# Attention layer: order of the first propagation step's matmuls on the tensor engine, and where the layer-norm statistics are taken on the vector engine

A Trainium2 kernel in raw Bass, reviewed for correctness before it was run.

## The reference

~~~python
import numpy as np
import jax
import jax.numpy as jnp
def _softmax(x, axis=-1):
    return jax.nn.softmax(x, axis=axis)
def _gelu(x):
    return jax.nn.gelu(x, approximate=True)
def _silu(x):
    return jax.nn.silu(x)
def _sigmoid(x):
    return jax.nn.sigmoid(x)
def _layernorm(x, axis=-1, eps=1e-05):
    m = jnp.mean(x, axis=axis, keepdims=True)
    v = jnp.var(x, axis=axis, keepdims=True)
    return (x - m) / jnp.sqrt(v + eps)
def _scatter_add(tgt, idx, src, axis=0):
    return tgt.at[idx].add(src)
def _segment_sum(src, seg, n):
    return jax.ops.segment_sum(src, seg, n)
kernel_name = 'mk_adj_resnorm_d4_adj_r2_6f4469'
def setup_inputs(seed: int=0):
    np.random.seed(seed)
    _w = jnp.asarray
    def _rec_inputs():
        import jax
        import jax.numpy as jnp
        _gk = jax.random.key(seed)
        x = -0.0005146 + 1 * jax.random.normal(jax.random.fold_in(_gk, 1), (8, 1024, 128), jnp.float32)
        _a = jax.random.bernoulli(jax.random.fold_in(_gk, 2), 0.015625, (8, 1024, 1024))
        adj = _a.astype(jnp.int32)
        return (x, adj)
    x, adj = _rec_inputs()
    def _L0_gnn_setup():
        import jax, jax.numpy as jnp
        import numpy as np
        B, N, C, OUT, S = (4, 1024, 128, 128, 25)
        DENSITY = 0.008
        key = jax.random.key(seed)
        kA, kX, kW = jax.random.split(key, 3)
        A = jax.random.bernoulli(kA, DENSITY, (B, N, N)).astype(jnp.int32)
        X = jax.random.normal(kX, (B, N, C), dtype=jnp.float32)
        W = jax.random.normal(kW, (2 * C, OUT), dtype=jnp.float32) * np.float32(1.0 / np.sqrt(2 * C))
        b = jnp.zeros((OUT,), dtype=jnp.float32)
        return {'A': A, 'X': X, 'W': W, 'b': b}
    _L0_gnn_all = _L0_gnn_setup()
    _L0_gnn_in = {k: v for k, v in _L0_gnn_all.items() if k in ('W', 'b')}
    del _L0_gnn_all
    def _L1_gnn_setup():
        import jax, jax.numpy as jnp
        import numpy as np
        ALPHA = 0.2
        SCALE_ATT = 1.0
        NEG_MASK = -9000000000000000.0
        key = jax.random.key(seed)
        k1, k2, k3, k4 = jax.random.split(key, 4)
        B, N, Din, Dout = (32, 512, 128, 128)
        h = jax.random.normal(k1, (B, N, Din), dtype=jnp.float32)
        adj = jax.random.randint(k2, (B, N, N), 0, 2, dtype=jnp.int32)
        W = jax.random.normal(k3, (Dout, Din), dtype=jnp.float32) * (1.0 / np.sqrt(Din))
        b = jnp.zeros((Dout,), dtype=jnp.float32)
        a = jax.random.normal(k4, (2 * Dout,), dtype=jnp.float32) * 0.1
        return {'h': h, 'adj': adj, 'W': W, 'b': b, 'a': a}
    _L1_gnn_all = _L1_gnn_setup()
    _L1_gnn_in = {k: v for k, v in _L1_gnn_all.items() if k in ('W', 'b', 'a')}
    del _L1_gnn_all
    def _L2_gnn_setup():
        import jax, jax.numpy as jnp
        import numpy as np
        ALPHA = 0.2
        NEG_BIG = -9000000000000000.0
        key = jax.random.key(seed)
        k1, k2, k3, k4 = jax.random.split(key, 4)
        B, N, Fin, Fout = (16, 512, 128, 128)
        h = jax.random.normal(k1, (B, N, Fin), dtype=jnp.float32)
        adj = jax.random.randint(k2, (B, N, N), 0, 2, dtype=jnp.int32)
        def xavier(k, shape, gain=1.414):
            fan_in, fan_out = (shape[0], shape[1])
            bound = gain * np.sqrt(6.0 / (fan_in + fan_out))
            return jax.random.uniform(k, shape, jnp.float32, -bound, bound)
        W = xavier(k3, (Fin, Fout))
        a = xavier(k4, (2 * Fout, 1))
        return {'h': h, 'adj': adj, 'W': W, 'a': a}
    _L2_gnn_all = _L2_gnn_setup()
    _L2_gnn_in = {k: v for k, v in _L2_gnn_all.items() if k in ('W', 'a')}
    del _L2_gnn_all
    def _L3_gnn_setup():
        import jax, jax.numpy as jnp
        import numpy as np
        B, N, H = (64, 512, 128)
        NEG = -1000.0
        key = jax.random.key(seed)
        k = jax.random.split(key, 6)
        s = 1.0 / np.sqrt(H).astype(np.float32)
        return {'inputs': jax.random.normal(k[0], (B, N, H), dtype=jnp.float32), 'dep_adjs': jax.random.randint(k[1], (B, N, N), 0, 2, dtype=jnp.int32), 'att_W': jax.random.normal(k[2], (H, H), dtype=jnp.float32) * s, 'W0': jax.random.normal(k[3], (H, H), dtype=jnp.float32) * s, 'b0': jnp.zeros((H,), dtype=jnp.float32), 'W1': jax.random.normal(k[4], (H, H), dtype=jnp.float32) * s, 'b1': jnp.zeros((H,), dtype=jnp.float32)}
    _L3_gnn_all = _L3_gnn_setup()
    _L3_gnn_in = {k: v for k, v in _L3_gnn_all.items() if k in ('att_W', 'W0', 'b0', 'W1', 'b1')}
    del _L3_gnn_all
    return {'x': x, 'adj': adj, 'L0_gnn_W': _L0_gnn_in['W'], 'L0_gnn_b': _L0_gnn_in['b'], 'L1_gnn_W': _L1_gnn_in['W'], 'L1_gnn_b': _L1_gnn_in['b'], 'L1_gnn_a': _L1_gnn_in['a'], 'L2_gnn_W': _L2_gnn_in['W'], 'L2_gnn_a': _L2_gnn_in['a'], 'L3_gnn_att_W': _L3_gnn_in['att_W'], 'L3_gnn_W0': _L3_gnn_in['W0'], 'L3_gnn_b0': _L3_gnn_in['b0'], 'L3_gnn_W1': _L3_gnn_in['W1'], 'L3_gnn_b1': _L3_gnn_in['b1']}
def reference(x, adj, L0_gnn_W, L0_gnn_b, L1_gnn_W, L1_gnn_b, L1_gnn_a, L2_gnn_W, L2_gnn_a, L3_gnn_att_W, L3_gnn_W0, L3_gnn_b0, L3_gnn_W1, L3_gnn_b1):
    import jax
    import jax.numpy as jnp
    def _L0_gnn_ref(A, X, W, b):
        import jax, jax.numpy as jnp
        import numpy as np
        B, N, C, OUT, S = (4, 1024, 128, 128, 25)
        DENSITY = 0.008
        mask = A != 0
        neg_inf = jnp.float32(-jnp.inf)
        pri = -jnp.arange(N, dtype=jnp.float32)
        scores = jnp.where(mask, pri, neg_inf)
        vals, idx = jax.lax.top_k(scores, S)
        valid = vals > neg_inf
        feats = jax.vmap(lambda x, i: x[i])(X, idx)
        feats = jnp.where(valid[..., None], feats, neg_inf)
        agg = feats.max(axis=2)
        degree = mask.sum(axis=-1)
        agg = jnp.where((degree <= S)[..., None], jnp.maximum(agg, 0.0), agg)
        h = jnp.concatenate([X, agg], axis=-1)
        out = jax.nn.relu(jnp.einsum('bnf,fo->bno', h, W) + b)
        return out
    def _L1_gnn_ref(h, adj, W, b, a):
        import jax, jax.numpy as jnp
        import numpy as np
        ALPHA = 0.2
        SCALE_ATT = 1.0
        NEG_MASK = -9000000000000000.0
        z = jnp.einsum('bnd,od->bno', h, W) + b
        Dout = z.shape[-1]
        a1, a2 = (a[:Dout], a[Dout:])
        s1 = jnp.einsum('bnd,d->bn', z, a1)
        s2 = jnp.einsum('bnd,d->bn', z, a2)
        e = jax.nn.leaky_relu(s1[:, :, None] + s2[:, None, :], negative_slope=ALPHA)
        e = jnp.where(adj > 0, e, NEG_MASK) * SCALE_ATT
        attention = jax.nn.softmax(e, axis=-1)
        h_prime = jnp.einsum('bij,bjd->bid', attention, z)
        return jax.nn.elu(h_prime)
    def _L2_gnn_ref(h, adj, W, a):
        import jax, jax.numpy as jnp
        import numpy as np
        ALPHA = 0.2
        NEG_BIG = -9000000000000000.0
        Fout = W.shape[1]
        Wh = jnp.einsum('bnf,fo->bno', h, W)
        a1, a2 = (a[:Fout, 0], a[Fout:, 0])
        f1 = Wh @ a1
        f2 = Wh @ a2
        e = jax.nn.leaky_relu(f1[:, :, None] + f2[:, None, :], negative_slope=ALPHA)
        attention = jnp.where(adj > 0, e, jnp.float32(NEG_BIG))
        attention = jax.nn.softmax(attention, axis=2)
        h_prime = jnp.einsum('bij,bjo->bio', attention, Wh)
        return jax.nn.elu(h_prime)
    def _L3_gnn_ref(inputs, dep_adjs, att_W, W0, b0, W1, b1):
        import jax, jax.numpy as jnp
        import numpy as np
        B, N, H = (64, 512, 128)
        NEG = -1000.0
        mask = jnp.where(dep_adjs == 1, 0.0, NEG).astype(inputs.dtype)
        q = jnp.einsum('bnh,hk->bnk', inputs, att_W)
        score = jnp.einsum('bnk,bmk->bnm', q, inputs) / jnp.sqrt(jnp.asarray(H, inputs.dtype))
        att_adjs = jax.nn.softmax(score + mask, axis=-1)
        x = inputs
        for W, b in ((W0, b0), (W1, b1)):
            xw = jnp.einsum('bnh,hk->bnk', x, W) + b
            x = jnp.tanh(jnp.einsum('bnm,bmk->bnk', att_adjs, xw))
        return x
    x = _layernorm(x + _L0_gnn_ref(adj, x, L0_gnn_W, L0_gnn_b), axis=-1)
    x = _layernorm(x + _L1_gnn_ref(x, adj, L1_gnn_W, L1_gnn_b, L1_gnn_a), axis=-1)
    x = _layernorm(x + _L2_gnn_ref(x, adj, L2_gnn_W, L2_gnn_a), axis=-1)
    x = _layernorm(x + _L3_gnn_ref(x, adj, L3_gnn_att_W, L3_gnn_W0, L3_gnn_b0, L3_gnn_W1, L3_gnn_b1), axis=-1)
    return x
_drawn_inputs = setup_inputs
def setup_inputs(seed=0):
    import zlib
    import numpy as np
    out = dict(_drawn_inputs(seed))
    spreads = {'L0_gnn_b': (0.0, 0.1),
     'L1_gnn_b': (0.0, 0.1),
     'L3_gnn_b0': (0.0, 0.1),
     'L3_gnn_b1': (0.0, 0.1)}
    factors = {}
    for name, (base, spread) in spreads.items():
        noise = np.random.default_rng([zlib.crc32(name.encode()), seed]).standard_normal(out[name].shape)
        drawn = base * np.exp(spread * noise) if base else spread * noise
        out[name] = jnp.asarray(drawn.astype(out[name].dtype))
    for name, factor in factors.items():
        out[name] = (out[name] * factor).astype(out[name].dtype)
    return out
~~~

## The kernel before

This version passed the check below.

Parts that the change does not touch are left out, as marked.

~~~python
import concourse.bass as bass
from concourse import mybir
from contextlib import ExitStack
F32 = mybir.dt.float32
BF16 = mybir.dt.bfloat16
F16 = mybir.dt.float16
I32 = mybir.dt.int32
U32 = mybir.dt.uint32
U8 = mybir.dt.uint8
ALU = mybir.AluOpType
ACT = mybir.ActivationFunctionType
AX = mybir.AxisListType
P = 128
SAMPLES = 25
NEG_SLOPE = 0.2
EPS = 1e-5
GROUP = 4
TOP = 32
PARTS = 3
HALF = 4
RING = 4
LOWEST = -3.0e38
CHOSEN = (2, 3)
PICK = 4
PICKS = -(-SAMPLES // PICK)
RSQRT_GUESS = float(0x5f3759df)
class Signal:
    def __init__(self, ctx, nc, name, per, unit=1, ahead=0):
        self.sem = ctx.enter_context(nc.semaphore(name))
# ... lines 30 to 32 left out
    def raised_by(self, instruction):
        return instruction.then_inc(self.sem, self.unit)
class Steps:
    def __init__(self, eng):
        self.settle = eng.drain
    def done(self, instruction):
        pass
    def link(self, instruction):
        self.settle()
FEED = {0: (1, 2), 1: (1, 3), 2: (2, 0), 3: (2, 1)}
SIDE = {"layer 0": [("keys", 1, 1)],
# ... lines 44 to 53 left out
def build_graph_layers(nc, x, adj, w0, b0, w1, b1, a1, w2, a2, watt, w3a, b3a, w3b, b3b, out):
    B, N, C = x.shape
    T = N // P
    PAIRS = T // 2
    G = N // GROUP
    GP = P // GROUP
    LOOPED = B - 2
# ... lines 61 to 65 left out
    with ExitStack() as ctx:
        def sb(name, shape, dt=F32):
            return ctx.enter_context(nc.sbuf_tensor(name, shape, dt))
        def ps(name, shape, dt=F32):
            return ctx.enter_context(nc.psum_tensor(name, shape, dt))
# ... lines 71 to 173 left out
        x_split = ctx.enter_context(nc.semaphore("x_split"))
# ... lines 175 to 182 left out
        weights = ctx.enter_context(nc.semaphore("weights"))
        consts = ctx.enter_context(nc.semaphore("consts"))
        reps_ready = ctx.enter_context(nc.semaphore("reps_ready"))
        setup_psum = ctx.enter_context(nc.semaphore("setup_psum"))
        setup_done = ctx.enter_context(nc.semaphore("setup_done"))
# ... lines 188 to 198 left out
        gathers_begun = ctx.enter_context(nc.semaphore("gathers_begun"))
# ... lines 200 to 239 left out
        N_CONST = 8 + GROUP
# ... lines 241 to 249 left out
        WEIGHTS_IN = 16 * len(loads)
        @block.sync
        def _(sp):
# ... lines 253 to 256 left out
            def load_x(b, slot):
                if not (isinstance(b, int) and b < 2):
                    sp.wait_ge(out_stored.sem, out_stored.at(b - 1, 0))
                sp.dma_start(xs[slot][:, :, :], x_tiles[b]).then_inc(x_loaded[slot].sem, 16)
            def graph(b, slot, in_loop):
                if exists(b, 1, B, in_loop):
# ... lines 263 to 323 left out
        def _(act):
# ... lines 325 to 355 left out
            def norm_half(b, slot, layer):
                act.wait_ge(norm_scale.sem, norm_scale.at(b, layer + 1))
                for t in range(T // 2, T):
                    if layer == 3 and t == T - 1:
                        act.wait_ge(x_normed.sem, x_normed.at(b, 4))
                    last = nc.scalar.activation(xs[slot][:, t, :], xs[slot][:, t, :], ACT.Identity,
                                                scale=rstd[:, t:t + 1], bias=offset[:, t:t + 1])
                x_normed2.raised_by(last)
            def take_xw(b, step, src):
                for h in range(2):
                    tiles = slice(HALF * h, HALF * h + HALF)
                    act.wait_ge(xw_psum.sem, xw_psum.at(b, 2 * step + h + 1))
                    xw_ready.raised_by(nc.scalar.copy(values[:, tiles, 0:C], src[:, tiles, :]))
            def gat(b, slot, layer, in_loop):
                l = layer - 1
# ... lines 371 to 373 left out
                nc.scalar.activation(col_gain[:, :], col_gap[:, :], ACT.Exp, scale=NEG_SLOPE - 1.0,
                                     bias=col_shift[:, 0:1])
                row_gain_ready.raised_by(nc.scalar.activation(row_gain[:, :], low, ACT.Exp, scale=1.0 - NEG_SLOPE,
                                                              bias=row_shift[:, 0:1]))
                value_gain_ready.raised_by(nc.scalar.activation(
                    values[:, :, C:C + 1].rearrange("p t a -> p (t a)"), col_gap[:, :], ACT.Exp))
                act.wait_ge(sum_psum.sem, sum_psum.at(b, layer))
                sum_ready.raised_by(nc.scalar.copy(value_sum[:, 0:C], side[0:1, 512:512 + C]))
                act.wait_ge(value_gain_ready.sem, value_gain_ready.at(b, layer))
                for t in range(T):
                    if t % HALF == 0:
                        act.wait_ge(z_psum.sem, z_psum.at(b, 2 * l + t // HALF + 1))
                    last = nc.scalar.activation(values[:, t, 0:C], high_t[:, t, :], ACT.Copy,
                                                scale=values[:, t, C:C + 1])
                z_ready.raised_by(last)
                feed(b, slot, layer, 0, in_loop)
# ... lines 390 to 399 left out
            def graph(b, slot, in_loop):
# ... lines 401 to 403 left out
                for h in range(2):
                    act.wait_ge(pooled_turned.sem, pooled_turned.at(b, h + 1))
                    pooled_t_ready.raised_by(nc.scalar.copy(pooled_t[:, halves[h]], high[:, halves[h]]))
                feed(b, slot, 0, 0, in_loop)
                feed(b, slot, 0, 1, in_loop)
# ... lines 409 to 415 left out
                for t in range(T + 2):
                    if t < T:
                        act.wait_ge(row_max.sem, row_max.at(b, t + 1))
                        if t >= 3:
                            act.wait_ge(att_turned.sem, att_turned.at(b, t - 2))
                        att_exp.raised_by(nc.scalar.activation(work[:, t % 3, :], (low, high)[t % 2], ACT.Exp,
                                                               bias=neg_max[:, t:t + 1]))
                    if t >= 2:
                        act.wait_ge(att_turned.sem, att_turned.at(b, t - 1))
                        att_t_ready.raised_by(nc.scalar.copy(probs_t[:, :, (t - 2) * P:(t - 1) * P], side_t))
                if exists(b, 2, B, in_loop):
                    narrow(b + 2, slot, FEED[2][1], True)
                for h in range(2):
                    act.wait_ge(att_heads.sem, att_heads.at(b, h + 1))
                    att_tanh.raised_by(nc.scalar.activation(xt[:, halves[h]], low[:, halves[h]], ACT.Tanh))
                take_xw(b, 1, high_t)
                feed(b, slot, 3, 0, in_loop)
                act.wait_ge(att_tanh.sem, att_tanh.at(b, 2))
                act.wait_ge(xw_ready.sem, xw_ready.at(b, 4))
                for h in range(2):
                    tiles = slice(HALF * h, HALF * h + HALF)
                    act.wait_ge(att_heads.sem, att_heads.at(b, 2 + h + 1))
                    att_tanh.raised_by(nc.scalar.activation(head[:, tiles, :], low_t[:, tiles, :], ACT.Tanh))
                feed(b, slot, 3, 1, in_loop)
                norm_half(b, slot, 3)
# ... lines 441 to 480 left out
            for b in range(LOOPED, B):
                graph(b, b % 2, False)
        @block.tensor
        def _(pe):
            def turn_adj(b, slot, t):
# ... lines 486 to 488 left out
                for j in range(T):
                    last = nc.tensor.transpose(turn[:, j, :], adj_bf[:, t % 2, j * P:(j + 1) * P], ident_bf[:, :])
                adj_turned.raised_by(last)
            def pack(b, slot, pair):
                if not (isinstance(b, int) and b == 0 and pair == 0):
                    pe.wait_ge(packed_read.sem, packed_read.at(b, pair))
                for t in (2 * pair, 2 * pair + 1):
                    pe.wait_ge(adj_t_ready.sem, adj_t_ready.at(b, t + 1))
                    for j in range(T):
                        last = nc.tensor.matmul(packed[:, t % 2, j * GP:(j + 1) * GP],
                                                adj_t[slot][:, j, t * P:(t + 1) * P], pack_w[:, :],
                                                start=True, stop=True)
# ... lines 501 to 509 left out
            def add_bias(dst, i):
                for h in range(2):
                    nc.tensor.matmul(dst[:, HALF * h:HALF * h + HALF, :], ones_bf[:, :],
                                     bias_parts[:, i, :, :].to_broadcast([PARTS, HALF, P]),
                                     start=True, stop=False, skip_group_check=True)
            def project(dst, w, tiles, biased):
                for t in tiles:
                    last = nc.tensor.matmul(dst[:, t, :], xt[:, t * P:(t + 1) * P], w, start=not biased,
                                            stop=True, skip_group_check=True)
                return last
            def turn_x(b, slot, layer):
                for h in range(2):
                    if layer:
                        half_normed = (x_normed, x_normed2)[h]
                        pe.wait_ge(half_normed.sem, half_normed.at(b, layer))
                    for t in range(HALF * h, HALF * h + HALF):
                        last = nc.tensor.transpose(low[:, t * P:(t + 1) * P], xs[slot][:, t, :], ident[:, :])
                    x_turned.raised_by(last)
            def gat(b, slot, layer, in_loop):
# ... lines 529 to 531 left out
                for h in range(2):
                    pe.wait_ge(xt_ready.sem, xt_ready.at(b, 2 * layer + h + 1))
                    last = nc.tensor.matmul(high[:, halves[h]], gat_srow[l][:, 1, :], xt[:, halves[h]],
                                            start=True, stop=True)
                col_row_psum.raised_by(last)
                for half in halves:
                    last = nc.tensor.matmul(low[:, half], gat_srow[l][:, 0, :], xt[:, half], start=True, stop=True)
                row_psum.raised_by(last)
                for t in range(T):
                    last = nc.tensor.matmul(side[:, 2 * t:2 * t + 2], xt[:, t * P:(t + 1) * P],
                                            gat_srow[l][:, :, 0], start=True, stop=True)
                cols_psum.raised_by(last)
                for h in range(2):
                    last = nc.tensor.matmul(side[0:1, 512:512 + C], x_sum[:, h:h + 1], w[:, :], start=(h == 0),
                                            stop=(l == 1 and h == 1))
                if l == 0:
                    last = nc.tensor.matmul(side[0:1, 512:512 + C], n_nodes[:, :], b1_row[:, :], start=False,
                                            stop=True)
                sum_psum.raised_by(last)
                pe.wait_ge(col_row_read.sem, col_row_read.at(b, layer))
                if l == 0:
                    add_bias(high_t, 1)
                z_psum.raised_by(project(high_t, w[:, :], range(HALF), l == 0))
                z_psum.raised_by(project(high_t, w[:, :], range(HALF, T), l == 0))
                pe.wait_ge(row_gain_ready.sem, row_gain_ready.at(b, layer))
                pe.wait_ge(sum_ready.sem, sum_ready.at(b, layer))
                for t in range(T):
                    if t == HALF:
                        pe.wait_ge(z_ready.sem, z_ready.at(b, layer))
                    nc.tensor.matmul(heads[:, t, 0:C + 1], iso_row[:, t * P:(t + 1) * P], value_sum[:, :],
                                     start=(t % 2 == 0), stop=False, skip_group_check=True)
                for j in range(T):
                    pe.wait_ge(gat_probs.sem, gat_probs.at(b, l * T + j + 1))
                    for t in range(T):
                        last = nc.tensor.matmul(heads[:, t, 0:C + 1], probs_t[:, j, t * P:(t + 1) * P],
                                                values[:, j, :], start=False, stop=(j == T - 1),
                                                skip_group_check=True)
                        if j == T - 1 and t % 2 == 1:
                            gat_heads.raised_by(last)
                feed(b, slot, layer, in_loop)
            def graph(b, slot, in_loop):
# ... lines 573 to 577 left out
                for t in range(T):
                    last = nc.tensor.transpose(side[0:1, t * P:(t + 1) * P], isolated[slot][:, t:t + 1],
                                               ident[:, :])
                iso_turned.raised_by(last)
                pe.wait_ge(xt_ready.sem, xt_ready.at(b, 2))
                add_bias(low_t, 0)
                project(low_t, w0_sb[:, 0, :], range(T), True)
                for h in range(2):
                    tiles = range(4 * h, 4 * h + 4)
                    pe.wait_ge(rows_pooled.sem, rows_pooled.at(b, 4 * h + 4))
                    for t in tiles:
                        last = nc.tensor.transpose(high[:, t * P:(t + 1) * P], pooled[:, t, :], ident[:, :])
                    pooled_turned.raised_by(last)
                    pe.wait_ge(pooled_t_ready.sem, pooled_t_ready.at(b, h + 1))
                    for t in tiles:
                        last = nc.tensor.matmul(low_t[:, t, :], pooled_t[:, t * P:(t + 1) * P], w0_sb[:, 1, :],
                                                start=False, stop=True, skip_group_check=True)
                    sage_psum.raised_by(last)
                feed(b, slot, 0, in_loop)
                pe.wait_ge(iso_ready.sem, iso_ready.at(b, 1))
                gat(b, slot, 1, in_loop)
                gat(b, slot, 2, in_loop)
                turn_x(b, slot, 3)
                for h in range(2):
                    pe.wait_ge(xt_ready.sem, xt_ready.at(b, 6 + h + 1))
                    last = nc.tensor.matmul(high[:, halves[h]], watt_sb[:, :], xt[:, halves[h]], start=True,
                                            stop=True)
                q_psum.raised_by(last)
                add_bias(low_t, 2)
                for h in range(2):
                    xw_psum.raised_by(project(low_t, w3_sb[0][:, :], range(HALF * h, HALF * h + HALF), True))
                pe.wait_ge(q_ready.sem, q_ready.at(b, 1))
                pe.wait_ge(xw_ready.sem, xw_ready.at(b, 2))
                for t in range(T + 2):
                    if t < T:
                        if t >= 2:
                            pe.wait_ge(att_exp.sem, att_exp.at(b, t - 1))
                        for half in halves:
                            last = nc.tensor.matmul((low, high)[t % 2][:, half], queries[:, t * P:(t + 1) * P],
                                                    xt[:, half], start=True, stop=True)
                        logits_psum.raised_by(last)
                    if t >= 2:
                        pe.wait_ge(diag_ready.sem, diag_ready.at(b, t - 1))
                        if t >= 3:
                            pe.wait_ge(att_t_ready.sem, att_t_ready.at(b, t - 2))
                        for m in range(T):
                            last = nc.tensor.matmul(side_t[:, m, :], work[:, (t - 2) % 3, m * P:(m + 1) * P],
                                                    recip_diag[:, t % 2, :], start=True, stop=True)
                        att_turned.raised_by(last)
                pe.wait_ge(att_t_ready.sem, att_t_ready.at(b, T))
                for h in range(2):
                    for m in range(T):
                        last = nc.tensor.matmul(low[:, halves[h]], values[:, m, 0:C], probs_t[:, m, halves[h]],
                                                start=(m == 0), stop=(m == T - 1))
                    att_heads.raised_by(last)
                add_bias(high_t, 3)
                for h in range(2):
                    pe.wait_ge(att_tanh.sem, att_tanh.at(b, h + 1))
                    xw_psum.raised_by(project(high_t, w3_sb[1][:, :], range(HALF * h, HALF * h + HALF), True))
                pe.wait_ge(xw_ready.sem, xw_ready.at(b, 4))
                for t in range(T):
                    for m in range(T):
                        last = nc.tensor.matmul(low_t[:, t, :], probs_t[:, m, t * P:(t + 1) * P], values[:, m, 0:C],
                                                start=(m == 0), stop=(m == T - 1))
                    if t % HALF == HALF - 1:
                        att_heads.raised_by(last)
                feed(b, slot, 3, in_loop)
            pe.wait_ge(consts, N_CONST)
            pe.wait_ge(setup_done, 1)
            for pair in range(3):
                feed_pair(0, 0, pair)
            pe.wait_ge(weights, WEIGHTS_IN)
            pe.wait_ge(reps_ready, 1)
            for l in range(2):
                nc.tensor.transpose(side[:, l * P:(l + 1) * P], gat_w[l][:, :], ident[:, :])
            for h in range(2):
                last = nc.tensor.matmul(side[:, 256:257], b1_rep, gat_a[0][:, h:h + 1],
                                        start=(h == 0), stop=(h == 1))
            last.then_inc(setup_psum, 1)
            pe.wait_ge(setup_done, 2)
            for l in range(2):
                w = gat_w[0] if l == 0 else gat_wt[1]
                for h in range(2):
                    last = nc.tensor.matmul(high[:, (2 * l + h) * P:(2 * l + h + 1) * P], w[:, :],
                                            gat_arep[l][:, h, :], start=True, stop=True)
            last.then_inc(setup_psum, 1)
            pe.wait_ge(setup_done, 3)
            def pick_rows(i):
                def spread_ids(g):
                    if i or g >= 2:
                        pe.wait_ge(ids_ready.sem, ids_ready.at(i, g - 1))
                    for k in range(PICK * g, min(PICK * g + PICK, SAMPLES)):
                        last = nc.tensor.matmul(id_psum[(i + g) % 2][:, k % PICK * P:(k % PICK + 1) * P],
                                                list_h[:, k:k + 1].to_broadcast([P, P]), ident_h[:, :],
                                                start=True, stop=True)
# ... lines 673 to 676 left out
                for g in range(PICKS):
# ... lines 678 to 681 left out
                    for j in range(T):
                        for part in range(PARTS):
                            last = nc.tensor.matmul(picked[(i + g) % 2][:, 0:w], x_parts[part][:, j * P:(j + 1) * P],
                                                    one_hot[(i + g) % 2][j][:, 0:w],
                                                    start=(j == 0 and part == 0),
# ... lines 687 to 690 left out
                pe.wait_ge(best_ready.sem, best_ready.at(i, 1))
                best_turned.raised_by(nc.tensor.transpose(side[:, 0:P], best_t, ident[:, :]))
            feed_pair(0, 0, 3)
            pe.wait_ge(x_split, 1)
# ... lines 695 to 704 left out
        def _(dve):
            steps = Steps(dve)
            done, settle, link = steps.done, steps.settle, steps.link
            def bc(ap, shape):
                return ap.to_broadcast(shape)
            def top_32(dst, src):
                for k in range(0, TOP, 8):
                    if k:
                        for i in range(2):
                            done(nc.vector.match_replace(out=src[i], in_to_replace=dst[:, i, k - 8:k],
                                                         in_values=src[i], imm_value=0.0))
                        settle()
                    for i in range(2):
                        done(nc.vector.max(dst[:, i, k:k + 8], src[i]))
                    settle()
            def find_keys(b, slot, pair):
# ... lines 721 to 726 left out
                for i in range(2):
                    done(nc.vector.scalar_tensor_tensor(out=keys[:, i, :], in0=packed[:, i, :], scalar=0.0,
                                                        in1=group_key[:, :], op0=ALU.is_gt, op1=ALU.mult))
                settle()
# ... lines 731 to 733 left out
            def find_members(b, slot, pair):
                two = slice(2 * pair, 2 * pair + 2)
                link(nc.vector.tensor_copy(top_int[:, :, :], top_keys[:, :, :]))
                done(nc.vector.tensor_scalar(top_base[:, :, :], top_int[:, :, :], GROUP, 2,
                                             ALU.logical_shift_right, ALU.logical_shift_left))
                for bit in range(GROUP):
                    done(nc.vector.tensor_scalar(top_bit[:, bit, :, :], top_int[:, :, :], bit, 1,
                                                 ALU.logical_shift_right, ALU.bitwise_and))
                settle()
                for bit in range(GROUP):
                    done(nc.vector.scalar_tensor_tensor(out=members[:, :, bit, :], in0=top_base[:, :, :],
                                                        scalar=float(bit), in1=top_bit[:, bit, :, :],
                                                        op0=ALU.subtract, op1=ALU.mult))
# ... lines 747 to 749 left out
                link(nc.vector.scalar_tensor_tensor(out=missing[:, :, :], in0=first, scalar=0.0,
                                                    in1=bc(top_members[:, :, 0:1], [P, 2, SAMPLES]),
                                                    op0=ALU.is_equal, op1=ALU.mult))
                link(nc.vector.tensor_tensor(row_f[:, :, :], missing[:, :, :], first, ALU.add))
                link(nc.vector.tensor_scalar(row_f[:, :, :], row_f[:, :, :], -1.0, float(N), ALU.mult, ALU.add))
                rows_ready.raised_by(nc.vector.tensor_scalar(rows[:, two, :], row_f[:, :, :], float(N - 1),
                                                             row_base[:, 0:1], ALU.min, ALU.add))
                if pair == PAIRS - 1:
                    dve.wait_ge(rows_ready.sem, rows_ready.at(b, PAIRS))
                    link(nc.vector.tensor_scalar(row_base[:, :], row_base[:, :], float(N), None, ALU.add))
            def pool_tile(b, slot, t):
                ring = rows_gathered[t % RING]
                skipped = sum(c % RING == t % RING and not (isinstance(b, int) and b == 0 and c > t)
                              for c in CHOSEN)
                dve.wait_ge(ring.sem, ring.at(b, (t // RING + 1 - skipped) * SAMPLES))
                if t == 0 and not (isinstance(b, int) and b == 0):
                    dve.wait_ge(pooled_turned.sem, pooled_turned.at(b, 0))
                link(nc.vector.tensor_reduce(
                    pooled[:, t, :], gathered[:, t % RING, :].rearrange("p (k c) -> p c k", k=SAMPLES), AX.X, ALU.max))
                rows_pooled.raised_by(nc.vector.tensor_scalar(
                    pooled[:, t, :], pooled[:, t, :], connected[slot][:, t:t + 1], pool_floor[slot][:, t:t + 1],
                    ALU.mult, ALU.max))
            def side_work(b, slot, place, in_loop):
                stages = {"keys": find_keys, "members": find_members, "pool": pool_tile}
                for stage, ahead, i in SIDE[place]:
                    if exists(b, ahead, B, in_loop):
                        stages[stage](b + ahead, (slot + ahead) % 2, i)
            def layer_norm(slot):
                for t in range(T):
                    done(nc.vector.bn_stats(stats[:, t, :], xs[slot][:, t, :]))
                settle()
                for t in range(T):
                    done(nc.vector.bn_aggr(moments[:, t, :], stats[:, t, :]))
                settle()
                link(nc.vector.tensor_scalar(spread[:, :], moments[:, :, 1], EPS, None, ALU.add))
                link(nc.vector.tensor_scalar(guess[:, :], spread[:, :].bitcast(I32), 1, None,
                                             ALU.logical_shift_right))
                link(nc.vector.tensor_scalar(rstd[:, :].bitcast(I32), guess[:, :], -1.0, RSQRT_GUESS,
                                             ALU.mult, ALU.add))
                for _ in range(3):
                    link(nc.vector.tensor_tensor(error[:, :], rstd[:, :], rstd[:, :], ALU.mult))
                    link(nc.vector.scalar_tensor_tensor(out=error[:, :], in0=error[:, :], scalar=-0.5,
                                                        in1=spread[:, :], op0=ALU.mult, op1=ALU.mult))
                    link(nc.vector.scalar_tensor_tensor(out=rstd[:, :], in0=error[:, :], scalar=1.5,
                                                        in1=rstd[:, :], op0=ALU.add, op1=ALU.mult))
                norm_scale.raised_by(nc.vector.scalar_tensor_tensor(
                    out=offset[:, :], in0=moments[:, :, 0], scalar=-1.0, in1=rstd[:, :],
                    op0=ALU.mult, op1=ALU.mult))
                for t in range(T // 2):
                    last = nc.vector.tensor_scalar(xs[slot][:, t, :], xs[slot][:, t, :], moments[:, t, 0:1],
                                                   rstd[:, t:t + 1], ALU.subtract, ALU.mult)
                x_normed.raised_by(last)
            def gat(b, slot, layer, in_loop):
                side_work(b, slot, f"gat {layer}", in_loop)
                l = layer - 1
                dve.wait_ge(col_row_psum.sem, col_row_psum.at(b, layer))
                col_row_read.raised_by(nc.vector.tensor_reduce(top_score[:, 1:2], high, AX.X, ALU.max))
                dve.wait_ge(row_psum.sem, row_psum.at(b, layer))
                link(nc.vector.tensor_reduce(top_score[:, 0:1], low, AX.X, ALU.max))
                link(nc.vector.tensor_scalar(neg_top[:, :], top_score[:, 1:2], -1.0, neg_score_bias[:, l:l + 1],
                                             ALU.mult, ALU.add))
                dve.wait_ge(cols_psum.sem, cols_psum.at(b, layer))
                cols = side[:, 0:2 * T].rearrange("p (t h) -> p h t", h=2)
                done(nc.vector.tensor_scalar(col_gap[:, :], cols[:, 1, :], score_bias[:, l:l + 1], neg_top[:, 0:1],
                                             ALU.add, ALU.add))
                link(nc.vector.tensor_scalar(crest[:, :], top_score[:, 0:1], neg_top[:, 0:1], 0.0,
                                             ALU.subtract, ALU.max))
                nc.vector.tensor_scalar(row_shift[:, :], crest[:, :], neg_top[:, 0:1], NEG_SLOPE - 1.0,
                                        ALU.add, ALU.mult)
                shifts_ready.raised_by(nc.vector.tensor_scalar(col_shift[:, :], crest[:, :], NEG_SLOPE - 1.0, None,
                                                               ALU.mult))
                dve.wait_ge(row_gain_ready.sem, row_gain_ready.at(b, layer))
                for j in range(T):
                    gat_probs.raised_by(nc.vector.scalar_tensor_tensor(
                        out=probs_t[:, j, :], in0=row_gain[:, :], scalar=col_gain[:, j:j + 1],
                        in1=adj_t[slot][:, j, :], op0=ALU.max, op1=ALU.mult))
                side_work(b, slot, f"gat {layer} heads", in_loop)
                for t in range(0, T, 2):
                    dve.wait_ge(gat_heads.sem, gat_heads.at(b, (l * T + t) // 2 + 1))
                    gat_recip.raised_by(nc.vector.reciprocal(recip[:, t:t + 2], heads[:, t:t + 2, C]))
                for h in range(2):
                    tiles = slice(4 * h, 4 * h + 4)
                    dve.wait_ge(elu_ready.sem, elu_ready.at(b, 2 * l + h + 1))
                    link(nc.vector.scalar_tensor_tensor(out=xs[slot][:, tiles, :], in0=relu_part[:, tiles, :],
                                                        scalar=-1.0, in1=xs[slot][:, tiles, :],
                                                        op0=ALU.add, op1=ALU.add))
                    link(nc.vector.scalar_tensor_tensor(out=xs[slot][:, tiles, :], in0=exp_part[:, tiles, :],
                                                        scalar=1.0, in1=xs[slot][:, tiles, :],
                                                        op0=ALU.min, op1=ALU.add))
                layer_norm(slot)
            def graph(b, slot, in_loop):
                flat = xs[slot][:, :, :].rearrange("p t c -> p (t c)")
                side_work(b, slot, "layer 0", in_loop)
                for h in range(2):
                    dve.wait_ge(sage_psum.sem, sage_psum.at(b, h + 1))
                    link(nc.vector.scalar_tensor_tensor(out=flat[:, halves[h]], in0=low[:, halves[h]], scalar=0.0,
                                                        in1=flat[:, halves[h]], op0=ALU.max, op1=ALU.add))
                layer_norm(slot)
                gat(b, slot, 1, in_loop)
                gat(b, slot, 2, in_loop)
                side_work(b, slot, "attention", in_loop)
                for t in range(T + 1):
                    if t < T:
                        dve.wait_ge(logits_psum.sem, logits_psum.at(b, t + 1))
                        row_max.raised_by(nc.vector.tensor_reduce(neg_max[:, t:t + 1], (low, high)[t % 2], AX.X,
                                                                  ALU.max, negate=True))
                    if t >= 1:
                        dve.wait_ge(att_exp.sem, att_exp.at(b, t))
                        att_masked.raised_by(nc.vector.scalar_tensor_tensor(
                            out=work[:, (t - 1) % 3, :], in0=adj_u8[slot][:, t - 1, :],
                            scalar=isolated[slot][:, t - 1:t], in1=work[:, (t - 1) % 3, :],
                            op0=ALU.add, op1=ALU.mult, accum_out=row_sum[:, t - 1:t]))
                        settle()
                        link(nc.vector.reciprocal(recip[:, t - 1:t], row_sum[:, t - 1:t]))
                        if t >= 3:
                            dve.wait_ge(att_turned.sem, att_turned.at(b, t - 2))
                        diag_ready.raised_by(nc.vector.tensor_scalar(
                            recip_diag[:, (t + 1) % 2, :], ident[:, :], recip[:, t - 1:t], None, ALU.mult))
                side_work(b, slot, "steps", in_loop)
                for h in range(2):
                    dve.wait_ge(att_tanh.sem, att_tanh.at(b, 2 + h + 1))
                    link(nc.vector.tensor_tensor(
                        flat[:, halves[h]], flat[:, halves[h]],
                        head[:, HALF * h:HALF * h + HALF, :].rearrange("p t c -> p (t c)"), ALU.add))
                layer_norm(slot)
                side_work(b, slot, "end", in_loop)
            x_normed.raised_by(nc.vector.memset(row_base[:, :], 0.0))
            dve.wait_ge(consts, N_CONST)
            settle()
            dve.wait_ge(setup_done, 1)
            for pair in range(2):
                find_keys(0, 0, pair)
                find_members(0, 0, pair)
            dve.wait_ge(weights, WEIGHTS_IN)
            for l in range(2):
                for h in range(2):
                    nc.vector.tensor_copy(gat_arep[l][:, h, :], bc(gat_a[l][:, h:h + 1], [P, P]))
            nc.vector.tensor_copy(b1_rep, bc(b1_col[:, 0:1], [P, P])).then_inc(reps_ready, 1)
            nc.vector.memset(ones_bf[:, :], 1.0)
            for k in range(PARTS):
                link(nc.vector.tensor_copy(bias_part, bias_in[:, :, :, :] if k == 0 else bias_rest))
                link(nc.vector.tensor_tensor(bias_rest, bias_in[:, :, :, :] if k == 0 else bias_rest, bias_part,
                                             ALU.subtract))
                if k == 0:
                    last = nc.vector.tensor_scalar(bias_parts[:, :, :, :], bias_part, ident[0:PARTS, 0:1], None,
                                                   ALU.mult)
                else:
                    last = nc.vector.scalar_tensor_tensor(
                        out=bias_parts[:, :, :, :], in0=bias_part, scalar=ident[0:PARTS, k:k + 1],
                        in1=bias_parts[:, :, :, :], op0=ALU.mult, op1=ALU.add)
                settle()
            def make_one_hot(i, g):
# ... lines 902 to 938 left out
            dve.wait_ge(x_loaded[0].sem, x_loaded[0].at(0, 2))
            x_flat = xs[0][:, :, :].rearrange("p t c -> p (t c)")
            for part in range(PARTS):
                rest = x_rest if part else x_flat
# ... lines 943 to 957 left out
_INS = ['x', 'adj', 'L0_gnn_W', 'L0_gnn_b', 'L1_gnn_W', 'L1_gnn_b', 'L1_gnn_a', 'L2_gnn_W', 'L2_gnn_a',
        'L3_gnn_att_W', 'L3_gnn_W0', 'L3_gnn_b0', 'L3_gnn_W1', 'L3_gnn_b1']
def kernel(**inputs):
# ... lines 961 to 966 left out
    for name in _INS:
        a = _np.ascontiguousarray(inputs[name])
        arrays[f"in_{name}_dram"] = a
        args.append(nc.dram_tensor(f"in_{name}_dram", a.shape, _mybir.dt.from_np(a.dtype), kind="ExternalInput").ap())
    out = nc.dram_tensor("out_0_dram", inputs["x"].shape, _mybir.dt.float32, kind="ExternalOutput").ap()
    build_graph_layers(nc, *args, out)
    r = _run(nc, [arrays], core_ids=[0])
    return r.results[0]["out_0_dram"]
~~~

## The change

The tensor engine idles at the end of the attention loop while the last row tiles pass through exp, masking and transposition. The change fills those gaps with the first half of the first propagation step, whose transposed probabilities are already complete, two source tiles per late trip and the rest right after the loop. On the vector engine, the `bn_stats` of each half of the nodes now follow directly after that half's residual add. They therefore run while the other half is still being produced, and `layer_norm` starts at the aggregation.

~~~diff
--- before.py
+++ after.py
@@ -607,30 +607,36 @@
                 for h in range(2):
                     xw_psum.raised_by(project(low_t, w3_sb[0][:, :], range(HALF * h, HALF * h + HALF), True))
                 pe.wait_ge(q_ready.sem, q_ready.at(b, 1))
                 pe.wait_ge(xw_ready.sem, xw_ready.at(b, 2))
+                def first_step(h, tiles):
+                    for m in tiles:
+                        last = nc.tensor.matmul(low[:, halves[h]], values[:, m, 0:C], probs_t[:, m, halves[h]],
+                                                start=(m == 0), stop=(m == T - 1))
+                    return last
                 for t in range(T + 2):
                     if t < T:
                         if t >= 2:
                             pe.wait_ge(att_exp.sem, att_exp.at(b, t - 1))
                         for half in halves:
                             last = nc.tensor.matmul((low, high)[t % 2][:, half], queries[:, t * P:(t + 1) * P],
                                                     xt[:, half], start=True, stop=True)
                         logits_psum.raised_by(last)
+                    if t == T:
+                        pe.wait_ge(att_exp.sem, att_exp.at(b, T - 1))
+                    if t >= T:
+                        first_step(0, range(2 * (t - T), 2 * (t - T) + 2))
                     if t >= 2:
                         pe.wait_ge(diag_ready.sem, diag_ready.at(b, t - 1))
                         if t >= 3:
                             pe.wait_ge(att_t_ready.sem, att_t_ready.at(b, t - 2))
                         for m in range(T):
                             last = nc.tensor.matmul(side_t[:, m, :], work[:, (t - 2) % 3, m * P:(m + 1) * P],
                                                     recip_diag[:, t % 2, :], start=True, stop=True)
                         att_turned.raised_by(last)
+                att_heads.raised_by(first_step(0, range(4, T)))
                 pe.wait_ge(att_t_ready.sem, att_t_ready.at(b, T))
-                for h in range(2):
-                    for m in range(T):
-                        last = nc.tensor.matmul(low[:, halves[h]], values[:, m, 0:C], probs_t[:, m, halves[h]],
-                                                start=(m == 0), stop=(m == T - 1))
-                    att_heads.raised_by(last)
+                att_heads.raised_by(first_step(1, range(T)))
                 add_bias(high_t, 3)
                 for h in range(2):
                     pe.wait_ge(att_tanh.sem, att_tanh.at(b, h + 1))
                     xw_psum.raised_by(project(high_t, w3_sb[1][:, :], range(HALF * h, HALF * h + HALF), True))
@@ -773,11 +779,12 @@
                 stages = {"keys": find_keys, "members": find_members, "pool": pool_tile}
                 for stage, ahead, i in SIDE[place]:
                     if exists(b, ahead, B, in_loop):
                         stages[stage](b + ahead, (slot + ahead) % 2, i)
+            def half_stats(slot, h):
+                for t in range(HALF * h, HALF * h + HALF):
+                    done(nc.vector.bn_stats(stats[:, t, :], xs[slot][:, t, :]))
             def layer_norm(slot):
-                for t in range(T):
-                    done(nc.vector.bn_stats(stats[:, t, :], xs[slot][:, t, :]))
                 settle()
                 for t in range(T):
                     done(nc.vector.bn_aggr(moments[:, t, :], stats[:, t, :]))
                 settle()
@@ -835,16 +842,18 @@
                                                         op0=ALU.add, op1=ALU.add))
                     link(nc.vector.scalar_tensor_tensor(out=xs[slot][:, tiles, :], in0=exp_part[:, tiles, :],
                                                         scalar=1.0, in1=xs[slot][:, tiles, :],
                                                         op0=ALU.min, op1=ALU.add))
+                    half_stats(slot, h)
                 layer_norm(slot)
             def graph(b, slot, in_loop):
                 flat = xs[slot][:, :, :].rearrange("p t c -> p (t c)")
                 side_work(b, slot, "layer 0", in_loop)
                 for h in range(2):
                     dve.wait_ge(sage_psum.sem, sage_psum.at(b, h + 1))
                     link(nc.vector.scalar_tensor_tensor(out=flat[:, halves[h]], in0=low[:, halves[h]], scalar=0.0,
                                                         in1=flat[:, halves[h]], op0=ALU.max, op1=ALU.add))
+                    half_stats(slot, h)
                 layer_norm(slot)
                 gat(b, slot, 1, in_loop)
                 gat(b, slot, 2, in_loop)
                 side_work(b, slot, "attention", in_loop)
@@ -870,8 +879,9 @@
                     dve.wait_ge(att_tanh.sem, att_tanh.at(b, 2 + h + 1))
                     link(nc.vector.tensor_tensor(
                         flat[:, halves[h]], flat[:, halves[h]],
                         head[:, HALF * h:HALF * h + HALF, :].rearrange("p t c -> p (t c)"), ALU.add))
+                    half_stats(slot, h)
                 layer_norm(slot)
                 side_work(b, slot, "end", in_loop)
             x_normed.raised_by(nc.vector.memset(row_base[:, :], 0.0))
             dve.wait_ge(consts, N_CONST)
~~~

## The check

The check is the build for the chip, then a run in the instruction-level simulator with its race detector on. The run must end, and the outputs must be finite and agree with the reference within bounds. The ways it can end:

A. it passes
B. a data race: two accesses to the same memory (SBUF, PSUM or DRAM) that nothing orders, a PSUM bank conflict among them
C. a semaphore race: a wait that different increments can meet, or an increment or clear that is not ordered with a wait and can change what the wait sees
D. deadlock or hang: instructions wait on each other for ever, whether the build finds the cycle, the simulator stops, or the run times out
E. NaN or inf turns up in an output or on the way
F. wrong values: finite, but they differ from the reference by more than the check allows
G. a read of memory that was never written or still holds another tile's data, or an access out of bounds
H. the build refuses the kernel: no space, an operand or instruction that the hardware rules do not allow, or a check of the builder such as low-precision accumulation
I. the chip stops the program with an error

## The review, before the run

With N = 1024, T = 8. Taking `halves` as the two 512-column slices, which its uses imply, `low` and `high` span two PSUM banks each and half 0 of `low` is exactly one bank.

**`low[:, halves[0]]`, written earlier than before.** Its last earlier use is logits tile t = 6, since `(low, high)[t % 2]` sends t = 7 to `high`. Its readers are the vector engine's `row_max` 7 and the scalar engine's exp 7. The exp waits for `row_max.at(b, t + 1)`, so the new `pe.wait_ge(att_exp.sem, att_exp.at(b, T - 1))`, which asks for 7, covers both. It is even redundant: at t = 7 the tensor engine waits for `att_t_ready` 5, and the scalar engine raises that after exp t = 6 in its own order. While the new matmuls run, exp t = 7 and `row_max` 8 read `high`, and the probability copies read `side_t`. Neither is this bank.

**`probs_t[:, m, halves[0]]`, read before all eight tiles exist.** Half 0 is query tiles 0 to 3, so four copies are needed. The wait at t = 7 is `att_t_ready.at(b, 5)`, so five are complete. Later copies write columns 640 to 1023 of every m while columns 0 to 511 are read. The bytes are disjoint but interleaved by stride, so a detector that used bounding ranges would object. `pack` already reads `adj_t[slot][:, j, t * P:(t + 1) * P]` after a per-tile wait in the passing version, probably beside the next tile's copy. This place deserves the least trust, and it holds on exact bytes.

**Accumulation group.** m runs 0,1 at t = 8, then 2,3 at t = 9, then 4..7 after the loop. `start` is set only at m = 0 and `stop` only at m = 7. The matmuls in between carry `start=True` but write `side_t`. The Trainium skill's page on PSUM says a starting matmul clears written-bits only in the bank and quadrants it writes, so the open sum in `low` survives. Nothing reads that bank until `att_heads` is raised.

**Half 1 and `high`.** `first_step(1, range(T))` and `add_bias(high_t, 3)` still follow `att_t_ready.at(b, T)`. That wait implies all exps and all copies are done.

**`values` and `xt`.** `values` is covered by `xw_ready.at(b, 2)` before the loop. It is overwritten only after `xw_psum` 3, which the tensor engine raises after both halves. The tanh into `xt` waits for `att_heads` 1, which follows every logits matmul in tensor order. The scalar engine reads bank 0 of `low` while the tensor engine writes bank 1, as before.

**Counts.** `att_heads` rises 1 + 1 + 2 = 4 times per graph, as before, and `at(b, 1)` and `at(b, 2)` still name halves 0 and 1. No other increment changed.

**Deadlock.** The added wait needs exp t = 6, which needs `row_max` 7 and `att_turned` 4. Logits 6 and turn 4 were issued at tensor trips 6 and 5, so there is no cycle. Raising `att_heads` 1 before the last `att_t_ready` wait is harmless, because the scalar engine reaches that tanh only after its own eight copies.

**Layer norm.** `layer_norm` has three visible call sites: layer 0, `gat` and the last layer. Each gained `half_stats(slot, h)` inside its half loop, so all eight `stats` tiles are written before each aggregation. The residual write is issued through `link`, which drains, so `bn_stats` reads settled data. Half h covers tiles 4h to 4h+3, the same columns as `halves[h]` and `tiles`. The first `settle()` of `layer_norm` remains, so `bn_aggr` sees finished statistics.

The next half's add touches other columns of `xs`. The previous layer's `bn_aggr` reads of `stats` are many drains earlier. The scalar engine rewrites `xs` only after `norm_scale`, which comes after those drains.

**Shapes and numerics.** Operands, dtypes and summation order over m are unchanged. The `bn_stats` width is still 128.

A: 93%, B: 3%, C: 0.5%, D: 1%, E: 0.3%, F: 1%, G: 0.4%, H: 0.7%, I: 0.1%

Forecast: A

## The result

The version passed the check.

## Why

The change does two things. It starts the first half of the propagation step inside the attention loop, and it moves the `bn_stats` calls up behind each half's residual add. The version passed; the orderings below are read from the code.

**The bank of `low` that is reused early.** The uses of `halves` imply two slices of 512 columns, so half 0 of `low` fills one PSUM bank. With T = 8, `(low, high)[t % 2]` puts the logits of trips 0, 2, 4 and 6 in `low`, and those of trip 7 in `high`. The new work starts at trip 8 behind `pe.wait_ge(att_exp.sem, att_exp.at(b, T - 1))`, which asks for 7, the exp of row tile 6. That exp had itself waited for `row_max.at(b, t + 1)`, so both readers of the bank are done. The exp and row maximum of tile 7 read `high`. Had the loop count been odd, the last logits tile would have sat in `low` and this wait would have been one too small.

**The partly filled `probs_t`.** Half 0 needs query tiles 0 to 3, which are four copies. At trip 7 the tensor engine has passed `att_t_ready.at(b, t - 2)` with value 5, so columns 0 to 639 are written. Later copies write columns 640 and up, while `first_step(0, ...)` reads 0 to 511. Half 1 reads up to column 1023 and stays behind `att_t_ready.at(b, T)`. Moving it into the loop as well would have read columns before their copies.

**The open sum.** Tiles 0 and 1 are added at trip 8, 2 and 3 at trip 9, and 4 to 7 after the loop. `start=(m == 0)` and `stop=(m == T - 1)` therefore each occur once per half. The transposing matmuls in between carry `start=True`, but into `side_t`. The Trainium skill's page "PSUM — Partial Sum Buffer" says such a start clears the written-bits of the bank and quadrants it writes, and no others. Had `side_t` shared the bank, the sum would have been lost; no version with that layout was run.

**The increments.** `first_step` has its own local `last`, and the loop over m sets `last` again after it returns, so `att_turned.raised_by(last)` still belongs to the eighth transposing matmul. `att_heads` still rises four times per graph, with half 0 first. The scalar engine meets its first `att_heads` wait only after its own eight copies, so raising it earlier cannot release a tanh too soon. The earlier raise also follows all logits matmuls, the last readers of `xt` before that tanh overwrites it.

**The statistics.** Each call of `layer_norm` now follows a loop that calls `half_stats(slot, h)` for h = 0 and 1, in layer 0, in `gat` and in the last layer. Each stands after a `link`, which drains, so the statistics read finished sums. The `settle()` at the head of `layer_norm` orders `bn_aggr` after them. Forgetting one of the three sites would have aggregated whatever `stats` held before: an earlier layer's statistics or, at layer 0 of the first graph, none that this code had written.

**Not settled.** No run leaves out the added `att_exp` wait. Engine order may already cover it: `att_t_ready` 5 comes from a copy issued after that exp on the scalar engine. Whether the race detector would accept that order alone was not run. A pass also does not show that the `probs_t` reads and writes overlapped in time, or how finely the detector compares addresses. The definitions of `halves`, `low`, `high` and `side_t` are left out above; their layout is inferred from use.

## On a chip

The simulator pass leaves open a run on a chip, in results and in time saved; no chip run is shown. The PSUM page of the Trainium skill makes two engines in one bank and quadrant at once an error, and by the code the new matmuls and the concurrent readers use different banks, provided the tensors lie as their uses imply.

## The review in hindsight

The forecast was right. The deciding step was counting two values at the point of the first new matmul: `att_exp` at 7, which frees `low`, and `att_t_ready` at 5 against the four copies that half 0 needs. The review also checked that the `start=True` matmuls between the pieces of the sum go to `side_t`.

One statement is not tested by the run. The review calls the new `att_exp` wait "even redundant", because the scalar engine raises `att_t_ready` 5 after the exp "in its own order". That argument takes the increment of a later copy on one engine as proof that the earlier exp has finished. The kernel states the dependency with a semaphore, and a version without it was not run. The forecast did not rest on this remark.

The worry about bounding ranges was a fair one to name. The parallel with `pack` reading `adj_t` was offered only as probable, and the pass does not show whether the two accesses met in time.

## What to carry to other kernels

When part of an accumulation is pulled forward into a pipelined loop, count two things at its first instruction: the last reader of the destination bank, and how many pieces of each input are known complete there. Then check that every starting matmul, and every transpose, issued while the sum is open writes another bank or other quadrants, since a start clears the written-bits of its own, a transpose of 1- or 2-byte elements does so whatever its flag, and a mistake can give wrong numbers without an error. When a step is moved out of a shared helper, check that every caller gained it, after the drain that settles its input.
